# A change to a kernel

A Trainium2 kernel in raw Bass. Each change is traced through the code before it is run; then its result is given, and at the end why.

## The inputs

The reference program's inputs, by name, type and shape:

~~~text
x: float32 [2, 2048, 512]
cond_1024: float32 [2, 512]
L0_cond_Wx: float32 [512, 512]
L0_cond_Wh: float32 [512, 512]
L0_cond_b: float32 [512]
L0_ffn_w1: float32 [2048, 512]
L0_ffn_b1: float32 [2048]
L0_ffn_w2: float32 [512, 2048]
L0_ffn_b2: float32 [512]
~~~

## The kernel

This version passes the check below. Parts that the changes do not touch are left out, as marked.

~~~python
from contextlib import ExitStack
import concourse.bass as bass
from concourse import mybir
ALU = mybir.AluOpType
ACT = mybir.ActivationFunctionType
F32 = mybir.dt.float32
BF16 = mybir.dt.bfloat16
F16 = mybir.dt.float16
U16 = mybir.dt.uint16
I16 = mybir.dt.int16
I32 = mybir.dt.int32
AX_X = mybir.AxisListType.X
AX_XY = mybir.AxisListType.XY
AX_XYZ = mybir.AxisListType.XYZ
P = 128
BATCH, T, D, F = 2, 2048, 512, 2048
KT = D // P
FT = F // P
COLS = P
CHUNKS = COLS // BATCH
STEPS = T // CHUNKS
SEAM = COLS - BATCH
GUESS = 20
FIXED = 12
assert FIXED % 4 == 0 and STEPS % 2 == 0
F16_BOUND = 60000.0
LEFT_OUT = 2.0 ** -11
WH_SCALE = 256.0
SEAM_TOL = 2.0 ** -17
GTOK = 512
NTOK = BATCH * T
GROUPS = NTOK // GTOK
SLOTS_PER_GROUP = GTOK // COLS
FIRST_GROUP = (STEPS - GUESS) // SLOTS_PER_GROUP
assert FIRST_GROUP * SLOTS_PER_GROUP == STEPS - GUESS == FIXED
X_ORDER = tuple((i + FIRST_GROUP) % GROUPS for i in range(GROUPS))
HALF = GTOK // 2
SUM_BANK, CROSS_BANK = 2, 3
GUESS_FROM = 15
def chain_bank(i):
    return (i + 1) % 2
def guess_of(n):
    step = STEPS - GUESS + (n - GUESS_FROM) // 2
    return step if n >= GUESS_FROM and (n - GUESS_FROM) % 2 == 0 and step < STEPS else None
KEPT, SPILL = 4, 3
LAST = 4
HELD = (8, 9, 10, 11)
PLACE = {0: 0, 1: 1, 2: 2, 3: 3, 5: 0, 6: 1, 7: 2}
SPILLED = (5, 6, 7)
TURNS = (1, 5, 6, 7, 3, 0, 2, LAST)
TOKENS = (5, 3, 6, 4, 7, 0, 1, 2)
def tokens(g):
    return TOKENS[g]
STORED_AT = {1: 1, 5: 0, 6: 3, 7: 0, 3: 3, 0: 0, 2: 2}
Q_SLOT = {6: 5, 7: 4, 3: 0, 0: 1, 2: 2, LAST: 6}
AHEAD = 2
assert GROUPS == KEPT + SPILL + 1
QUARTERS = 4
PAIRS = FT // 2
LAST_TURN = GROUPS - 1
SECOND_UNCHECKED = 2
ORDER = (LAST, 3, 0, 1, 2, 5, 6, 7)
# ... lines 63 to 68 stand in the diff
SCALE_ROW_BANK, SCALE_BANK = 0, 1
ROW_BANK, COUNT_BANK = 7, 7
BESIDE_FIX = {4: (0, 3), 5: (3, 6), 6: (6, 9), 7: (9, 12), 8: (12, 15), 9: (15, 18),
              10: (18, 20), 11: (20, 23), 12: (23, 26)}
def holder_of(i):
    before = [e for e in range(i) if FIRST_BANK[e] == FIRST_BANK[i]]
    return before[-1] if before else None
def first_tile(i):
    return (i + 2) % FT
ACC_RING = 4
LATE = HELD[0]
SCALED_PAIRS = (GROUPS - 1) * PAIRS + LATE // 2
EPS = 1e-8
ROUND = 1.5 * 2.0 ** 23
ACT_MAX = 255.0
W_MIN, W_MAX = -128.0, 127.0
LOWEST = -1.0e30
BITS_UNIT = 2.0 ** -24
HQ_RING = 8
OWN = (0, 4, 8, 12)
Y_RING = KT
TOGETHER = 3
IDLE_START = 7
IDLE_HIDDEN = (4, 4)
IDLE_BANK = 7
SPARE_BANK, HIDDEN_BANK = 4, 5
SEAM_LINKS = 4
def rnn_ffn_program(nc, xT, h0T, wx, wh, bT, w1, b1T, w2, b2T, ident, yT):
    with ExitStack() as ctx:
        def sb(name, shape, dt):
            return ctx.enter_context(nc.sbuf_tensor(name, shape, dt))
        def sem(name):
            return ctx.enter_context(nc.semaphore(name))
        arena_words = (STEPS * KT * COLS + (1 + STEPS) * D + FT * GTOK
                       + HQ_RING * GTOK // 2 + GTOK)
        arena = sb("arena", [P, arena_words], F32)
        def part(at, words, dtype=F32):
            area = arena[:, at:at + words]
            return area if dtype == F32 else area.bitcast(dtype)
        xw_words = STEPS * KT * COLS
        xw_area = part(0, xw_words)
        xw = xw_area.rearrange("p (s k c) -> p s k c", s=STEPS, k=KT)
        q_words = GROUPS * KT * GTOK // 2
        q_ints = part(0, q_words, U16).rearrange("p (g k t) -> p g k t", g=GROUPS, k=KT)
        q = part(0, q_words, F16).rearrange("p (g k t) -> p g k t", g=GROUPS, k=KT)
        states_flat = part(xw_words, (1 + STEPS) * D)
        states = states_flat.rearrange("p (s k c) -> p s k c", k=KT, c=COLS)
        x_in = states_flat[:, D:D + KT * NTOK].rearrange("p (g k t) -> p g k t", g=GROUPS, k=KT)
        work = xw_words + (1 + STEPS) * D
        fixed_words = FIXED * KT * COLS
        fixed_flat = part(work, fixed_words)
        fixed = fixed_flat.rearrange("p (s k c) -> p s k c", k=KT, c=COLS)
        wx_sb = part(work, 2048).rearrange("p (k n) -> p k n", k=KT)
        w_in = part(work + 2048, 4096).rearrange("p (a n) -> p a n", a=2)
        assert fixed_words == 2048 + 4096
        after_fixed = work + fixed_words
        wh_sb = part(after_fixed, 2048).rearrange("p (k n) -> p k n", k=KT)
        wh_high = part(after_fixed + 2048, 1024, F16).rearrange("p (k n) -> p k n", k=KT)
        guess = part(after_fixed + 3072, 512, F16).rearrange("p (a k c) -> p a k c", a=2, k=KT)
        error = guess
        idle_in = part(after_fixed + 3584, GTOK // 2, BF16)
        seam_diff = part(after_fixed + 3584, 512).rearrange("p (k c) -> p k c", k=KT)
        error_first = part(after_fixed + 3584, GTOK // 2, F16).rearrange("p (k c) -> p k c", k=KT)
        def error_of(t):
            return error_first if t == 0 else error[:, t % 2]
        keep_words = FT * GTOK
        keep_at = xw_words + D - keep_words
        assert keep_at + KEPT * keep_words == work + keep_words
        keep_flat = part(keep_at, KEPT * keep_words)
        keep = keep_flat.rearrange("p (g f t) -> p g f t", g=KEPT, f=FT)
        rings = work + keep_words
        hidden = part(rings, HQ_RING * GTOK // 2, U16).rearrange("p (r t) -> p r t", r=HQ_RING)
        hq = part(rings, HQ_RING * GTOK // 2, F16).rearrange("p (r t) -> p r t", r=HQ_RING)
        q_second_ints = part(rings, KT * GTOK // 2, U16).rearrange("p (k t) -> p k t", k=KT)
        q_second = part(rings, KT * GTOK // 2, F16).rearrange("p (k t) -> p k t", k=KT)
        first_at = xw_words + D
        assert first_at == keep_at + STORED_AT[TURNS[0]] * keep_words
        q_first_ints = part(first_at, KT * GTOK // 2, U16).rearrange("p (k t) -> p k t", k=KT)
        q_first = part(first_at, KT * GTOK // 2, F16).rearrange("p (k t) -> p k t", k=KT)
        u_own = part(rings + HQ_RING * GTOK // 2, GTOK, I16).rearrange(
# ... lines 149 to 158 stand in the diff
                  + [keep_at + 3 * keep_words + n * quarter_words for n in range(QUARTERS)]
                  + [keep_at + n * quarter_words for n in range(QUARTERS)]
                  + [keep_at + keep_words + n * quarter_words for n in range(2)])
        def fetched_pair(g, f):
            at = places[SPILLED.index(g) * QUARTERS + f // QUARTERS] + f % QUARTERS * GTOK
            return part(at, 2 * GTOK).rearrange("p (e t) -> p e t", e=2)
        def kept_at(g, f):
            if g in SPILLED:
                return places[SPILLED.index(g) * QUARTERS + f // QUARTERS] + f % QUARTERS * GTOK
            return keep_at + g * keep_words + f * GTOK
        def whole_half(g, c):
            at = kept_at(g, c * HALF_F)
            assert kept_at(g, c * HALF_F + QUARTERS) == at + quarter_words
            return part(at, HALF_F * GTOK, F16).rearrange("p (a w e z) -> p a w e z", w=2, e=2, z=GTOK)
        def whole_ints(g, pair):
            return part(kept_at(g, 2 * pair), GTOK, U16).rearrange("p (e t) -> p e t", e=2)
        def whole_part(g, c, t):
            return whole_half(g, c)[:, :, 0, :, t * HALF:(t + 1) * HALF]
        def whole_sum(g, m):
            held = whole_half(g, (m - 1) // 2)[:, :, 1, (m - 1) % 2, :]
            return held.rearrange("p a (e u) -> p a e u", e=2)
        y_scaled = part((last_tiles + KT) * GTOK, GTOK)
        assert (last_tiles + KT + 1) * GTOK <= keep_at
        assert Q_SLOT[LAST] * KT * GTOK // 2 >= last_tiles * GTOK
        w1_words = sb("w1_words", [P, KT * F // 2], F32)
        w1t = w1_words[:, :].bitcast(F16).rearrange("p (k f) -> p k f", k=KT)
        wx_sums = w1_words[:, 0:4 * 2 * HALF].rearrange("p (i k n) -> p i k n", i=4, k=2)
        w2t = sb("w2t", [P, FT, D], F16)
        w1_ints = w2t
        x_done = x_in[:, X_ORDER[2]:X_ORDER[2] + 2]
        assert X_ORDER[3] == X_ORDER[2] + 1
        w2_ints = x_done.bitcast(F16).rearrange("p g k t -> p (g k t)").rearrange(
            "p (i f) -> p i f", i=KT)
        w2_words = HALF_F * HALF // 2
        assert 4 * w2_words == KT * F // 2
        def w2_part(c, r):
            return w2t[:, c * HALF_F:(c + 1) * HALF_F, r * HALF:(r + 1) * HALF]
        def w2_sum(m):
            area = w1_words[:, m * w2_words:(m + 1) * w2_words].bitcast(F16)
            return area.rearrange("p (f n) -> p f n", f=HALF_F)
        def last_at(f):
            return f if f < HELD[0] else f - len(HELD)
        def last_pair(f):
            return last_keep[:, last_at(f):last_at(f) + 2, :]
        spill = nc.dram_tensor("spill", (SPILL, P, keep_words), F32, kind="Internal").ap()
        id32 = sb("id32", [P, P], F32)
        ones = sb("ones", [1, P], F32)
        b_sb = sb("b_sb", [P, KT], F32)
        b1_sb = sb("b1_sb", [P, FT], F32)
        b2_sb = sb("b2_sb", [P, KT], F32)
        w1_absmax = sb("w1_absmax", [P, FT], F32)
        w1_scale = sb("w1_scale", [P, FT], F32)
        w1_inv = sb("w1_inv", [P, FT], F32)
        w2_absmax = sb("w2_absmax", [P, KT], F32)
        w2_scale = sb("w2_scale", [P, KT], F32)
        w2_inv = sb("w2_inv", [P, KT], F32)
        slot_max = sb("slot_max", [P, 2 + STEPS], F32)
        seam_max = sb("seam_max", [P, 3], F32)
        wh_max = sb("wh_max", [P, 1], F32)
        error_max = sb("error_max", [P, 1], F32)
        stat = sb("stat", [P, 1], F32)
        stat_row = sb("stat_row", [1, 1], F32)
        seam_over = sb("seam_over", [P, 4], F32)
        guess_row = sb("guess_row", [1, 1], F32)
        ones_col = sb("ones_col", [P, 1], F32)
        redo_flag = sb("redo_flag", [1, 1], I32)
        s_in = sb("s_in", [P, 1], F32)
        s_in_inv = sb("s_in_inv", [P, 1], F32)
        hid_max = sb("hid_max", [P, 1], F32)
        s_hid = sb("s_hid", [P, 1], F32)
        s_hid_inv = sb("s_hid_inv", [P, 1], F32)
        s1 = sb("s1", [P, FT], F32)
        s1_inv = sb("s1_inv", [P, FT], F32)
        s1_bits = sb("s1_bits", [P, FT], F32)
        late_max = sb("late_max", [P, FT - LATE], F32)
        hid_parts = sb("hid_parts", [P, SCALED_PAIRS + FT - LATE], F32)
        bq1 = sb("bq1", [P, FT], F32)
        t1 = sb("t1", [P, FT], F32)
        scale1 = sb("scale1", [P, FT], F32)
        bias1 = sb("bias1", [P, FT], F32)
# ... lines 239 to 250 left out
        x_landed = [sem(f"x_landed{i}") for i in range(2)]
        w_landed = [sem(f"w_landed{i}") for i in range(2)]
        w_in_free = sem("w_in_free")
        idle_set = sem("idle_set")
        ones_set = sem("ones_set")
        wh_link = sem("wh_link")
        wh_split = sem("wh_split")
        w_link = sem("w_link")
        w1_turned = sem("w1_turned")
        w2_turned = sem("w2_turned")
        xw_acc = sem("xw_acc")
        xw_kept = sem("xw_kept")
        x_sums_ready = sem("x_sums_ready")
        wx_sums_ready = sem("wx_sums_ready")
        product = {n: sem(f"product{n}") for n in range(1, 8)}
        kept_p1 = sem("kept_p1")
        kept_p16 = sem("kept_p16")
        kept_p167 = sem("kept_p167")
        kept_10 = sem("kept_10")
        added_00 = sem("added_00")
        added_01 = sem("added_01")
        added_11 = sem("added_11")
        bits_set = sem("bits_set")
        guess_laid = sem("guess_laid")
        guess_z = sem("guess_z")
        guess_ready = sem("guess_ready")
        z_ready = sem("z_ready")
        sum_ready = sem("sum_ready")
        state_ready = sem("state_ready")
        fix_bits_set = sem("fix_bits_set")
        fixed_laid = sem("fixed_laid")
        fixed_z = sem("fixed_z")
        fixed_ready = sem("fixed_ready")
        error_ready = sem("error_ready")
        error_link = sem("error_link")
        fixed_copied = sem("fixed_copied")
        seams_moved = sem("seams_moved")
        stat_link = sem("stat_link")
        stat_ready = sem("stat_ready")
        stat_turned = sem("stat_turned")
        row_ready = sem("row_ready")
        stat_spread = sem("stat_spread")
        seams_judged = sem("seams_judged")
        seams_counted = sem("seams_counted")
        row_known = sem("row_known")
        row_spread = sem("row_spread")
        again_link = sem("again_link")
        q_again = sem("q_again")
        second_again = sem("second_again")
        scales_again = sem("scales_again")
        made_again = sem("made_again")
        kept_again = sem("kept_again")
        flag_ready = sem("flag_ready")
        flag_seen = sem("flag_seen")
        repair_begun = sem("repair_begun")
        sc_link = sem("sc_link")
        first_kept = sem("first_kept")
        q_ready = sem("q_ready")
        acc_ready = sem("acc_ready")
        half_ready = sem("half_ready")
        acc_seen = sem("acc_seen")
        acc_kept = sem("acc_kept")
        spare_kept = sem("spare_kept")
        kept_seen = sem("kept_seen")
        spilled = [sem(f"spilled{n}") for n in range(QUARTERS)]
        fetched = [sem(f"fetched{n}") for n in range(QUARTERS)]
        hid_ready = sem("hid_ready")
        hid_spread = sem("hid_spread")
        sums_scale_ready = sem("sums_scale_ready")
        scales1_ready = sem("scales1_ready")
        scales2_ready = sem("scales2_ready")
        relu_ready = sem("relu_ready")
        own_rounded = sem("own_rounded")
        own_ready = sem("own_ready")
        whole_made = sem("whole_made")
        whole_sums = sem("whole_sums")
        w2_sums = sem("w2_sums")
        quarter_made = sem("quarter_made")
        quarter_taken = sem("quarter_taken")
        hq_used = sem("hq_used")
        y_acc = sem("y_acc")
        y_half = sem("y_half")
        y_ready = sem("y_ready")
        xb_landed = [[sem(f"xb_landed{n}_{k}") for k in range(KT)] for n in range(2)]
        xb_begun = sem("xb_begun")
        xb_ready = sem("xb_ready")
        y_stored = [sem(f"y_stored{k}") for k in range(KT)]
        xT_v = xT.rearrange("(k p) (g t) -> g p k t", p=P, t=GTOK)
        yT_v = yT.rearrange("(k p) (g t) -> g k p t", p=P, t=GTOK)
        xTk_v = xT.rearrange("(k p) (g t) -> g k p t", p=P, t=GTOK)
        w1_v = w1.rearrange("(i a p) d -> i p a d", a=4, p=P)
        w2_v = w2.rearrange("(i p) f -> i p f", p=P)
        def load_flag(engine):
            return engine.value_load(redo_flag[:, :], min_val=0, max_val=P)
        def while_flagged(engine, flag, repair, then):
            with engine.If(flag != 0):
                with engine.Fori(1, CHUNKS) as r:
                    again = load_flag(engine)
                    with engine.If(again != 0):
                        repair(r)
                then()
        def wx_part(c, r):
            return wx_sb[:, 2 * c:2 * c + 2, r * HALF:(r + 1) * HALF]
        def x_part(i, c, t):
            return x_in[:, X_ORDER[i], 2 * c:2 * c + 2, t * HALF:(t + 1) * HALF]
        def x_sum(i, n):
            if n == 3:
                return x_part(i, 0, 1)
            if i < GROUPS - 2:
                free = xw_area[:, X_ORDER[GROUPS - 2 + i % 2] * KT * GTOK:][:, 0:KT * GTOK]
            else:
                free = x_in[:, X_ORDER[i - (GROUPS - 2)]].rearrange("p k t -> p (k t)")
            at = (1, 2, 4).index(n) * 2 * HALF
            return free[:, at:at + 2 * HALF].rearrange("p (k t) -> p k t", k=2)
        def xw_part(i, r, t):
            first = X_ORDER[i] * SLOTS_PER_GROUP + t * (SLOTS_PER_GROUP // 2)
            return xw[:, first:first + SLOTS_PER_GROUP // 2, 2 * r:2 * r + 2, :]
        block = ctx.enter_context(nc.Block())
        @block.sync
        def _(sp):
            wx_v = wx.rearrange("(k p) n -> k p n", p=P)
            for k in range(KT):
                nc.sync.dma_start(wx_sb[:, k, :], wx_v[k]).then_inc(wx_in[k], 16)
            nc.sync.dma_start(b_sb[:, :], bT).then_inc(small_in, 16)
            nc.sync.dma_start(id32[:, :], ident).then_inc(small_in, 16)
            def load_x(i, par, first=False):
                if not first:
                    sp.wait_ge(x_landed[par], (i - 2) * 8 if par == 0 else (i - 1) * 8)
                nc.sync.dma_start(x_in[:, X_ORDER[i]], xT_v[X_ORDER[i]]).then_inc(x_landed[par], 16)
            def load_w(g, par, piece):
                sp.wait_ge(w_in_free, g + 1)
                nc.sync.dma_start(*piece).then_inc(w_landed[par], 16)
            def w1_piece(i, par):
                return w_in[:, par, :].rearrange("p (a d) -> p a d", a=4), w1_v[i]
            load_x(1, 1, first=True)
            load_w(0, 0, w1_piece(0, 0))
            load_x(2, 0, first=True)
            nc.sync.dma_start(wh_sb[:, :, :], wh.rearrange("(k p) n -> p k n", p=P)).then_inc(wh_in, 16)
            load_w(1, 1, w1_piece(1, 1))
            load_x(3, 1)
            load_x(4, 0)
            load_w(2, 0, w1_piece(2, 0))
            load_x(5, 1)
            load_w(3, 1, w1_piece(3, 1))
            load_x(6, 0)
            load_w(4, 0, (w_in[:, 0, :], w2_v[0]))
            load_x(7, 1)
            for i in range(5, GROUPS):
                load_w(i, i % 2, (w_in[:, i % 2, :], w2_v[i - 4]))
            sp.wait_ge(product[3], GROUPS - 1)
            sp.wait_ge(w_in_free, 2 + KT)
            for n in range(FT):
                nc.sync.dma_start_transpose(w1t[:, :, n * P:(n + 1) * P],
                                            w1_ints[:, n, :]).then_inc(w1_turned, 16)
            sp.wait_ge(w1_turned, 16 * FT)
            sp.wait_ge(w_in_free, 2 + 2 * KT)
            for i in range(KT):
                nc.sync.dma_start_transpose(w2t[:, :, i * P:(i + 1) * P],
                                            w2_ints[:, i, :]).then_inc(w2_turned, 16)
            piece = keep_words // QUARTERS
            per = PAIRS // QUARTERS
            for s, g in enumerate(SPILLED):
                for n in range(QUARTERS):
                    sp.wait_ge(acc_kept, ACC_RING + TURNS.index(g) * PAIRS + (n + 1) * per)
                    if s > 0:
                        sp.wait_ge(spilled[n], 16 * s)
# ... lines 417 to 422 stand in the diff
                    sp.wait_ge(relu_ready, PAIRS - len(OWN))
                    sp.wait_ge(own_ready, len(OWN))
                elif k < 2 + QUARTERS:
# ... lines 426 to 432 stand in the diff
                nc.sync.dma_start(part(places[k], quarter_words),
                                  spill[s, :, n * piece:(n + 1) * piece]).then_inc(fetched[n], 16)
            def store(n):
                for d in range(KT):
# ... lines 437 to 444 stand in the diff
            load_again(0)
# ... lines 446 to 460 stand in the diff
        def _(pool):
            nc.gpsimd.dma_start(states[:, 0, :, 0:BATCH], h0T).then_inc(h0_in, 16)
            nc.gpsimd.dma_start(b1_sb[:, :], b1T).then_inc(b12_in, 16)
            nc.gpsimd.dma_start(b2_sb[:, :], b2T).then_inc(b12_in, 16)
            nc.gpsimd.memset(ones[:, :], 1.0).then_inc(ones_set, 1)
            nc.gpsimd.memset(ones_col[:, :], 1.0).then_inc(ones_set, 1)
            def x_sums(i):
                pool.wait_ge(x_landed[i % 2], i * 8 + 8 * (i % 2))
                if i == GROUPS - 2:
                    pool.wait_ge(xw_acc, KT)
                elif i > 2:
                    pool.wait_ge(product[4], i - 2)
                if i == GROUPS - 1:
                    pool.wait_ge(product[3], 1)
                done = 4 * (i - 1)
                nc.gpsimd.tensor_tensor(x_sum(i, 1), x_part(i, 0, 1), x_part(i, 0, 0),
                                        ALU.subtract).then_inc(x_sums_ready, 1)
                pool.wait_ge(x_sums_ready, done + 1)
                nc.gpsimd.tensor_tensor(x_sum(i, 3), x_part(i, 1, 1), x_part(i, 0, 1),
                                        ALU.subtract).then_inc(x_sums_ready, 1)
                nc.gpsimd.tensor_tensor(x_sum(i, 2), x_part(i, 1, 1), x_sum(i, 1),
                                        ALU.subtract).then_inc(x_sums_ready, 1)
                pool.wait_ge(x_sums_ready, done + 3)
                nc.gpsimd.tensor_tensor(x_sum(i, 4), x_part(i, 1, 0), x_sum(i, 2),
                                        ALU.subtract).then_inc(x_sums_ready, 1)
            for i in range(1, GROUPS):
                x_sums(i)
            pool.wait_ge(scales2_ready, 1)
            for n in range(GROUPS):
                for d in range(KT):
                    pool.wait_ge(xb_landed[n % 2][d], n // 2 * 16 + 16)
                    nc.gpsimd.tensor_scalar(xb(n)[:, d], xb(n)[:, d], bq2[:, d:d + 1], None,
                                            ALU.add).then_inc(xb_ready, 1)
        @block.tensor
        def _(pe):
            pe.sem_inc(acc_kept, ACC_RING)
            pe.sem_inc(hq_used, HQ_RING)
            pe.sem_inc(y_ready, Y_RING)
            pe.sem_inc(y_half, 1)
            def idle_products(n, at, weights, source):
                for _ in range(n):
                    nc.tensor.matmul(bank[:, at, :], weights, source, start=True, stop=True)
            pe.wait_ge(idle_set, 1)
            idle_products(IDLE_START, 7, idle_in[:, 0:P], idle_in)
            def half_product(n, at, weights, x_half, first=False):
                for k in range(2):
                    for j in range(2):
                        mm = nc.tensor.matmul(bank[:, at, j * HALF:(j + 1) * HALF],
                                              weights[:, k, j * P:(j + 1) * P], x_half[:, k, :],
                                              start=(first and j == 0 and k == 0), stop=(k == 1),
                                              skip_group_check=True)
                    if k == 0 and n == GUESS_FROM:
                        for at_guess in range(4, 8):
                            idle = nc.tensor.matmul(bank[:, at_guess, 0:2 * COLS], idle_in[:, 0:P],
                                                    idle_in[:, 0:2 * COLS], start=True, stop=True)
                        idle.then_inc(bits_set, 1)
                    elif k == 0 and guess_of(n) is not None:
                        if guess_of(n) == STEPS - GUESS + 1:
                            pe.wait_ge(wh_split, 1)
                        guess_step(guess_of(n))
                return mm
            def guess_bank(s, j):
                return bank[:, 4 + 2 * (s % 2) + j // 2, (j % 2) * COLS:(j % 2) * COLS + SEAM]
            def guess_step(s):
                n = s - (STEPS - GUESS)
                pe.wait_ge(guess_laid, n)
                for j in range(KT):
                    for k in range(KT):
                        if j == 0 and k % 2 == 0:
                            pe.wait_ge(guess_ready, 2 * (n - 1) + k // 2 + 1)
                        mm = nc.tensor.matmul(guess_bank(s, j), wh_high[:, k, j * P:(j + 1) * P],
                                              guess[:, (n - 1) % 2, k, 0:SEAM], start=False,
                                              stop=(k == KT - 1), skip_group_check=True)
                    if j % 2 == 1:
                        mm.then_inc(guess_z, 1)
            def products(n, at, state):
                for k in range(2):
                    pe.wait_ge(state_ready, n * KT + k + 1)
                    for j in range(KT):
                        nc.tensor.matmul(bank[:, at + j, 0:COLS], wh_sb[:, k, j * P:(j + 1) * P],
                                         state(k), start=(k == 0), stop=False)
                for j in range(KT):
                    for k in range(2, KT):
                        if j == 0:
                            pe.wait_ge(state_ready, n * KT + k + 1)
                        mm = nc.tensor.matmul(bank[:, at + j, 0:COLS],
                                              wh_sb[:, k, j * P:(j + 1) * P], state(k),
                                              start=False, stop=(k == KT - 1))
                    mm.then_inc(z_ready, 1)
            def main_pass(first):
                with pe.Fori(0, STEPS // 2) as half:
                    s = half * 2
                    for par in range(2):
                        if par == 1:
                            pe.wait_ge(kept_10, 2 * (GROUPS - 1))
                            pe.wait_ge(added_01, GROUPS - 1)
                        products(first + s + par, 4 - 4 * par, lambda k: states[:, s + par, k, :])
            def fix_step(t):
                def add(j, k):
                    at = 4 + 2 * (t % 2) + j // 2
                    first = (j % 2) * COLS
                    return nc.tensor.matmul(bank[:, at, first + BATCH:first + COLS],
                                            wh_high[:, k, j * P:(j + 1) * P],
                                            error_of(t - 1)[:, k, 0:SEAM], start=False,
                                            stop=(k == KT - 1), skip_group_check=True)
                pe.wait_ge(fixed_laid, t)
                pe.wait_ge(error_ready, 2 * t - 1)
                for j, k in ((0, 0), (1, 0), (0, 1), (1, 1), (2, 0), (3, 0)):
                    add(j, k)
                pe.wait_ge(error_ready, 2 * t)
                for j, k in ((0, 2), (0, 3), (1, 2), (1, 3)):
                    mm = add(j, k)
                mm.then_inc(fixed_z, 1)
                for j, k in ((2, 1), (2, 2), (2, 3), (3, 1), (3, 2), (3, 3)):
# ... lines 575 to 819 left out
            def quarter_product(at, weights, hidden_quarter, first=False):
# ... lines 821 to 827 left out
                mm.then_inc(quarter_made, 1)
            def products_by_quarters(i):
                g = ORDER[BY_QUARTERS[i]]
# ... lines 831 to 834 left out
                elif i > 1:
                    pe.wait_ge(y_ready, Y_RING + (BY_QUARTERS[i - 2] + 1) * KT)
# ... lines 837 to 852 left out
            for n in range(GROUPS):
                if n in BY_QUARTERS:
                    products_by_quarters(BY_QUARTERS.index(n))
                else:
                    second_products(PLAIN.index(n))
        @block.scalar
        def _(act):
            x0_v = xTk_v[X_ORDER[0]]
# ... lines 861 to 1058 left out
            for turn, g in enumerate(TURNS[:-1]):
# ... lines 1060 to 1062 left out
                staged = [s for s, h in enumerate(SPILLED)
                          if STORED_AT[h] == at and TURNS.index(h) < turn]
# ... lines 1065 to 1068 left out
                for pair in range(PAIRS):
# ... lines 1070 to 1072 left out
                    if staged and pair % (PAIRS // QUARTERS) == 0:
                        act.wait_ge(spilled[pair * QUARTERS // PAIRS], (staged[-1] + 1) * 16)
# ... lines 1075 to 1089 left out
            def ring_pair(i, f):
                g = ORDER[PLAIN[i]]
                if g in SPILLED:
                    act.wait_ge(fetched[f // QUARTERS], (SPILLED.index(g) + 1) * 16)
# ... lines 1094 to 1104 left out
            def whole_pairs(i, first, end):
                g = ORDER[BY_QUARTERS[i]]
                for pair in range(first, end):
                    if g in SPILLED:
                        act.wait_ge(fetched[2 * pair // QUARTERS], (SPILLED.index(g) + 1) * 16)
# ... lines 1110 to 1134 left out
            for i in range(2, len(BY_QUARTERS)):
                whole_pairs(i, 0, PAIRS)
        @block.vector
        def _(dve):
# ... lines 1139 to 1340 left out
            def group_states(g):
                at = tokens(g) * (KT * GTOK)
                if tokens(g) < FIRST_GROUP:
# ... lines 1344 to 1499 left out
            def output(i, tiles, last=False):
                n = PLAIN[i]
                for d in tiles:
                    dve.wait_ge(xb_ready, n * KT + d + 1)
                    if d == KT - 1 and not last:
                        dve.wait_ge(y_half, 1 + i + 1)
                        nc.vector.tensor_tensor(xb(n)[:, d], y_scaled[:, :], xb(n)[:, d],
# ... lines 1507 to 1512 left out
                    nc.vector.scalar_tensor_tensor(
                        out=xb(n)[:, d], in0=bank[:, 4 + d, :], scalar=s2_bits[:, d:d + 1],
                        in1=xb(n)[:, d], op0=ALU.mult, op1=ALU.add).then_inc(y_ready, 1)
            def ring_pair(i, f):
                g = ORDER[PLAIN[i]]
                if g in SPILLED:
                    dve.wait_ge(fetched[f // QUARTERS], (SPILLED.index(g) + 1) * 16)
# ... lines 1520 to 1543 left out
            def sum_1(i):
                g = ORDER[BY_QUARTERS[i]]
                dve.wait_ge(whole_made, i * PAIRS + PAIRS // 2)
                difference(g, 1, whole_part(g, 0, 1), whole_part(g, 0, 0))
            def sum_2(i):
                g = ORDER[BY_QUARTERS[i]]
# ... lines 1550 to 1552 left out
            def sum_3(i):
                g = ORDER[BY_QUARTERS[i]]
                difference(g, 3, whole_part(g, 1, 1), whole_part(g, 0, 1))
            def sum_4(i):
                g = ORDER[BY_QUARTERS[i]]
                dve.wait_ge(whole_sums, 4 * i + 2)
                difference(g, 4, whole_part(g, 1, 0), whole_sum(g, 2))
            def take(i, made, r, t, at, done):
                n = BY_QUARTERS[i]
                dve.wait_ge(quarter_made, 7 * i + made)
                if made > 1:
                    dve.wait_ge(quarter_taken, TAKEN * i + min(made - 1, TAKEN))
                for j in range(2):
                    d = 2 * r + j
                    dve.wait_ge(xb_ready, n * KT + d + 1)
                    block = xb(n)[:, d, t * HALF:(t + 1) * HALF]
# ... lines 1569 to 1600 left out
            for i in range(len(BY_QUARTERS)):
                chain_at, plain_at, other_at = QUARTER_BANKS[i % 2]
                more = i + 1 < len(BY_QUARTERS)
# ... lines 1604 to 1646 left out
~~~

## The check

Each version is built for the chip and then run in the instruction-level simulator with its race detector on. The run must end, and the outputs must be finite and agree with the reference within bounds. A version can fail by a data race, a semaphore race, a deadlock, NaN or inf, wrong values, a read of memory that it has not written, or a refusal by the build. The simulator fills memory that was never written with NaN and refuses most reads of bytes that still belong to an earlier tile.

## Change 1, to the kernel above

~~~diff
--- before.py
+++ after.py
@@ -63,6 +63,7 @@
 BY_QUARTERS = (2, 3, 4, 5, 6, 7)
 PLAIN = (0, 1)
 HALF_F = FT // 2
+FIRST_OWN = 5
 QUARTER_BANKS = ((0, 1, 2), (4, 5, 6))
 TAKEN = 5
 FIRST_BANK = (0, 1, 2, 3, 0, 1, 6, 4, 5, 2, 3, 0, 1, 6, 4, 5)
@@ -149,10 +150,11 @@
             "p (r t) -> p r t", r=2)
         last_tiles = FT - len(HELD)
         last_keep = part(0, last_tiles * GTOK).rearrange("p (f t) -> p f t", f=last_tiles)
-        xb_pair = [part(at, KT * GTOK).rearrange("p (k t) -> p k t", k=KT)
-                   for at in (last_tiles * GTOK, 0)]
+        slot_1, slot_2 = keep_at + keep_words, keep_at + 2 * keep_words
+        xb_at = ([last_tiles * GTOK, 0, last_tiles * GTOK, 0, last_tiles * GTOK]
+                 + [slot_1 + 2 * KT * GTOK, slot_1 + 3 * KT * GTOK, slot_2])
         def xb(n):
-            return xb_pair[n % 2]
+            return part(xb_at[n], KT * GTOK).rearrange("p (k t) -> p k t", k=KT)
         quarter_words = keep_words // QUARTERS
         assert KT * GTOK == quarter_words and last_tiles * GTOK == 3 * quarter_words
         places = ([quarter_words, 2 * quarter_words]
@@ -417,6 +419,8 @@
                     at = STORED_AT[g] * keep_words + n * piece
                     nc.sync.dma_start(spill[s, :, n * piece:(n + 1) * piece],
                                       keep_flat[:, at:at + piece]).then_inc(spilled[n], 16)
+            def quarters_to(g):
+                return BY_QUARTERS.index(ORDER.index(g)) + 1
             def fetch(k):
                 s, n = k // QUARTERS, k % QUARTERS
                 if k < 2:
@@ -426,7 +430,7 @@
                     sp.wait_ge(relu_ready, 2 * (PAIRS - len(OWN)))
                     sp.wait_ge(own_ready, 2 * len(OWN))
                 else:
-                    sp.wait_ge(quarter_made, 7 if k < 2 + 2 * QUARTERS else 14)
+                    sp.wait_ge(quarter_made, 7 * quarters_to(0 if k < 2 + 2 * QUARTERS else 1))
                 sp.wait_ge(spilled[n], 16 * SPILL)
                 if s > 0:
                     sp.wait_ge(fetched[n], 16 * s)
@@ -437,8 +441,10 @@
                     sp.wait_ge(y_ready, Y_RING + n * KT + d + 1)
                     nc.sync.dma_start(yT_v[tokens(ORDER[n]), d], xb(n)[:, d]).then_inc(y_stored[d], 16)
             def load_again(n):
+                if n >= FIRST_OWN:
+                    sp.wait_ge(quarter_made, 7 * (quarters_to(1) if n < GROUPS - 1 else quarters_to(2)))
                 for d in range(KT):
-                    if n > 1:
+                    if 1 < n < FIRST_OWN:
                         sp.wait_ge(y_stored[d], (n - 1) * 16)
                     nc.sync.dma_start(xb(n)[:, d], xTk_v[tokens(ORDER[n]), d]).then_inc(xb_landed[n % 2][d], 16)
             sp.wait_ge(acc_ready, GROUPS * PAIRS)
@@ -446,15 +452,32 @@
             sp.wait_ge(relu_ready, 1)
             sp.wait_ge(own_ready, 1)
             load_again(1)
-            fetches = {0: (2, 3), 1: (4, 5), 2: (6, 7), 3: (8,), 4: (9, 10), 5: (11,)}
             fetch(0)
             fetch(1)
-            for n in range(GROUPS):
-                store(n)
-                if n + 2 < GROUPS:
-                    load_again(n + 2)
-                for k in fetches.get(n, ()):
-                    fetch(k)
+            store(0)
+            load_again(2)
+            fetch(2)
+            fetch(3)
+            store(1)
+            load_again(3)
+            fetch(4)
+            fetch(5)
+            store(2)
+            load_again(4)
+            fetch(6)
+            fetch(7)
+            store(3)
+            load_again(5)
+            fetch(8)
+            fetch(9)
+            load_again(6)
+            store(4)
+            fetch(10)
+            fetch(11)
+            load_again(7)
+            store(5)
+            store(6)
+            store(7)
             for d in range(KT):
                 sp.wait_ge(y_stored[d], 16 * GROUPS)
         @block.gpsimd
~~~

### Trace

1. The diff, hunk by hunk.
- `FIRST_OWN = 5` is a new constant.
- `xb_pair` and `xb_pair[n % 2]` become `xb_at` with eight addresses. This touches the arena and every `xb(n)`.
- `quarters_to(g)` is new.
- `fetch` replaces the literals 7 and 14 on `quarter_made` by calls of it.
- `load_again` gets a `quarter_made` wait for n >= 5 and loses the `y_stored[d]` wait there. `xb_landed[n % 2][d]` is kept.
- The SP loop and the `fetches` table become a written-out order.

2. Addresses, in words.
- `keep_words` = 16*512 = 8192 and `keep_at` = 16384+512-8192 = 8704. `slot_1` = 16896, `slot_2` = 25088, and slot 3 starts at 33280.
- `last_tiles*GTOK` = 6144 and `KT*GTOK` = 2048.
- xb(0), xb(2) and xb(4) are 6144..8192. xb(1) and xb(3) are 0..2048. These are as before.
- xb(5) is 20992..23040, xb(6) is 23040..25088 and xb(7) is 25088..27136.
- All lie inside the arena, as they lie inside `keep_flat`. `y_scaled` at 8192..8704 is clear of them.

3. Fetch places: 2048, 4096; then 33280, 35328, 37376, 39424; then 8704, 10752, 12800, 14848; then 16896, 18944. The last one ends at 20992, where xb(5) begins. Does any fetched quarter overlap a new xb? No: the ends meet exactly, and slot 2 receives no fetch.

4. Who owned the new xb bytes? `kept_at(1, f)` = slot 1, and ORDER.index(1) = 3, so group 1 is turn n=3 with BY_QUARTERS index 1. `kept_at(2, f)` = slot 2, n=4, index 2.
- `quarters_to(0)` = 1, `quarters_to(1)` = 2, `quarters_to(2)` = 3.
- `fetch` therefore waits for 7 or 14, the old values.
- `load_again(5)` and `load_again(6)` wait for 14, and `load_again(7)` for 21.
- `take` reads `quarter_made` as 7*i + made, so 14 means all seven products of n=3 are complete and 21 those of n=4. The Trainium skill (TensorE: Matmul & The Clock Gate) states that matmuls complete in program order, so the count covers earlier operand reads.
- ACT's writes and DVE's `whole_sum` writes in the slot feed those products through `whole_made` and `whole_sums`. The data reuse of slots 1 and 2 closes on the `quarter_made` wait.

5. Deadlock? SP runs store(0), load 2, fetches 2 and 3, store(1), load 3, fetches 4 and 5, store(2), load 4, fetches 6 and 7, store(3), load 5, fetches 8 and 9, load 6, store(4), fetches 10 and 11, load 7, then stores 5 to 7.
- load 6 needs 14, which n=3 gives; load 3 for n=3 was issued long before.
- load 7 needs 21, from n=4, whose group 2 is resident and whose PE wait is on `y_ready` of index 0, n=2.
- Group 5 needs fetches 0 to 3, group 6 needs 4 to 7, group 7 needs 8 to 11. Each is issued before the store that depends on it. No cycle appears in the printed lines.

6. `fetched[n]`: fetch(9) has s=2 and n=1. It still does `sp.wait_ge(fetched[n], 16 * s)`, so 32 has been reached before the next 16 is issued. That closes the moved fetches. fetch(11) waits for `fetched[3]` >= 32 likewise.

7. `y_stored[d]`: store(n) adds 16. load 2 waits for 16 after store(0), load 3 for 32 after store(1), load 4 for 48 after store(2). Stores 3 to 7 then run with no wait until `16 * GROUPS` = 128. The total is the only value waited for from there, so no partial value can mislead.

8. `xb_landed[n % 2][d]` has the waiter `pool.wait_ge(xb_landed[n % 2][d], n // 2 * 16 + 16)`. The values for parity 0 are 16, 32, 48, 64 for n = 0, 2, 4, 6; parity 1 has the same for 1, 3, 5, 7. In the old code, load n waited for `y_stored[d]` >= (n-1)*16, that is, store n-2 complete. Store n-2 follows `y_ready`, which follows `xb_ready`, which follows the pool's wait for load n-2. Thus two loads never shared this semaphore in flight. Does the new code keep that?

9. Early trips: load 2, 3 and 4 keep the `y_stored` wait. Load 5 (parity 1, to 48) has lost it, but SP has just passed store(3), which waited for `y_ready` >= Y_RING + 3*4 + d + 1 for each d. `take` for n=3 waits for `xb_ready` >= 12+d+1, so load 3 had landed and the pool had passed its wait for 32. Load 5 closes.

10. Load 6 (parity 0, 48 to 64) needs load 4 landed and the pool past its wait for 48. SP's waits since issuing load 4 are:
- fetches 6 and 7 (`quarter_made` 7, `spilled`, `fetched`);
- store(3), `y_ready` for n=3;
- load 5, `quarter_made` 14;
- fetches 8 and 9, `quarter_made` 7, `spilled`, `fetched` >= 32;
- load 6 itself, `quarter_made` 14.

None needs xb(4). `y_ready` for n=3 requires `xb_ready` only to 16, while load 4 governs 17 to 20. `quarter_made` comes from products, and 14 counts through n=3 only. store(4), which would carry the proof, now stands after `load_again(6)`.

11. Could queue order save it? Both loads are SP DMAs onto the same `xb_landed[0][d]`. The Trainium skill (DMA: Bandwidth & Descriptors) says completion is not FIFO per issuing engine, and that with two DMAs in flight on one semaphore a wait for the first can pass on the second's early engine increments. With 32 already reached, load 4's partial +1s and load 6's +1s can together reach 48 while part of xb(4) has not landed. The pool would then add `bq2` to it.

12. Load 7 (parity 1) has the same gap against load 5. SP's waits between are `spilled`, `fetched`, `quarter_made` 7 and 14, `y_ready` for n=4 (`xb_ready` to 20) and `quarter_made` 21. None needs load 5, which feeds `xb_ready` 21 to 24. The pool's wait for 48 on `xb_landed[1][d]` is open to load 7.

13. Could left-out DVE lines order this? They would have to consume all of n=4's xb tiles before n=3's last `y_ready`. Lines 1569 to 1600 and 1604 to 1646 are not printed; the printed `take` ties each xb tile to its own group's products, which does not suggest such an order.

14. Weighing: addresses, slot reuse, fetch order and progress close. The fault met first is the semaphore `xb_landed[0][d]`, raised by load 6 while load 4 and the pool's wait for 48 are unordered with it, and then `xb_landed[1][d]` with loads 5 and 7. Missing data in xb(4) would only follow from that. The forecast is that the race detector reports a semaphore race at load 6.

Verdict before the run: it fails with a semaphore race (chance of passing: 8 in 100).

### Result

The version failed with a semaphore race.

~~~text
SemaphoreRace: SP (I-258) increments semaphore 209:xb_landed0_0 from 48 to 64 and is not ordered after Pool (I-407)'s wait for it >= 48, which can be met by SP (I-221) (incremented it to 48) and also by this update: on hardware the wait may pass after either.
~~~

## Trying a fix

Step 10 found it: SP I-258 is load 6, I-221 load 4, and Pool I-407 the wait for 48 at n=4, d=0. Step 12 gives loads 5 and 7 likewise. `xb_ready` at `(n - 2) * KT + d + 1` supplies the order without waiting for store(4).

~~~diff
--- before.py
+++ after.py
@@ -447,4 +447,6 @@
                     if 1 < n < FIRST_OWN:
                         sp.wait_ge(y_stored[d], (n - 1) * 16)
+                    elif n >= FIRST_OWN:
+                        sp.wait_ge(xb_ready, (n - 2) * KT + d + 1)
                     nc.sync.dma_start(xb(n)[:, d], xTk_v[tokens(ORDER[n]), d]).then_inc(xb_landed[n % 2][d], 16)
             sp.wait_ge(acc_ready, GROUPS * PAIRS)
~~~

The Pool raises `xb_ready` only after its `xb_landed` wait, so load 6 waits for 17 to 20 and load 7 for 21 to 24, after the waits for 48. Loads 4 and 5 are already issued and the Pool needs nothing later, so no cycle arises. No buffer or increment is added. The remaining risk is a data race that the first fault hid, likely only through left-out readers of slots 1 and 2. Chance of passing: 88 in 100.

The patched version passed the check.

The pass bears out the forecast; the patched version was not run on a chip. The patch cures the fault: by `xb_ready`, Pool has passed its wait before the same semaphore is raised again. For each `d` it gives up the overlap of load 6 with load 4 and of load 7 with load 5, which separate semaphores could keep. For load 5 the new wait, for 13 to 16, adds no order, since `store(3)` already implies it.

## Why change 1 failed

Before the change, load 6 followed `store(4)` and waited for `y_stored[d]` at 80, which proved Pool past its wait for load 4.

The deciding rule is in the message and the Trainium skill (DMA: Bandwidth & Descriptors): two DMAs in flight on one semaphore can fill the count before the first has fully landed. Load 6 would have been safe if ordered after Pool's wait, or after load 4's own increments; it was ordered after neither. A chip could therefore let Pool process a tile that load 4 has only partly written, with the late data landing over the result; not run.

The trace in hindsight. The forecast before the first run was right. Step 10 decided it by listing SP's waits between loads 4 and 6 and finding none that needs `xb(4)`. That step asked for more than the rule does, load 4 landed and Pool past its wait: order after load 4's increments alone would be enough. Its finding holds, since neither order was there.

Step 13 rested on left-out DVE lines, and steps 4, 5 and 9 partly on left-out code, for the slot reuse, for progress and for where the groups taken by quarters raise `y_ready`. The result settles step 13's doubt: the detector found no hidden order for load 6. The patched version keeps the addresses, SP's written order and the fetch order, and the check found no race or deadlock there. The second fault, loads 5 and 7 in step 12, was not reported in the failing run; the patched version orders those loads by the same `xb_ready` wait, which no run tested for them alone.

To carry over. When a load is moved ahead of a store, or loses a wait because its buffer is now its own, check the completion semaphore separately: list what the issuing engine waits for between two DMAs that raise it, and see whether any of it proves that the wait for the earlier value has passed, or that the earlier DMA has fully landed.
